# A change to a kernel

A Trainium2 kernel in raw Bass. Each change is traced through the code before it is run; then its result is given, and at the end why.

## The inputs

From the reference program:

~~~python
kernel_name = 'mk_perceiver_d4_seqx_r4_9edc8f'
~~~

The reference program's inputs, by name, type and shape:

~~~text
x: float32 [64, 32, 256]
ctx_1024: float32 [64, 257, 256]
fside_1x1xSxS2_0: float32 [1, 1, 32, 257]
mask_BxS2_ik0: int32 [64, 257]
mask_Bx1x1xS2_bf1: bool [64, 1, 1, 257]
L0_xattn_Wq_c: float32 [256, 256]
L0_xattn_bq_c: float32 [256]
L0_xattn_Wk_s: float32 [256, 256]
L0_xattn_bk_s: float32 [256]
L0_xattn_Wv_s: float32 [256, 256]
L0_xattn_bv_s: float32 [256]
L0_xattn_Wq_s: float32 [256, 256]
L0_xattn_bq_s: float32 [256]
L0_xattn_Wk_c: float32 [256, 256]
L0_xattn_bk_c: float32 [256]
L0_xattn_Wv_c: float32 [256, 256]
L0_xattn_bv_c: float32 [256]
L0_xattn_Wg: float32 [256, 512]
L0_xattn_bg: float32 [256]
L0_attn_w_q: float32 [256, 256]
L0_attn_w_k: float32 [256, 256]
L0_attn_w_v: float32 [256, 256]
L0_attn_w_o: float32 [256, 256]
L0_attn_b_o: float32 [256]
L0_ffn_ln_scale: float32 [256]
L0_ffn_ln_bias: float32 [256]
L0_ffn_attn_w: float32 [256, 256]
L0_ffn_attn_b: float32 [256]
L0_ffn_gate_w: float32 [8, 256]
L0_ffn_w1: float32 [8, 256, 1024]
L0_ffn_b1: float32 [8, 1024]
L0_ffn_w2: float32 [8, 1024, 256]
L0_ffn_b2: float32 [8, 256]
L0_ffn_next_w: float32 [256, 256]
L0_ffn_next_b: float32 [256]
L1_xattn_Wq: float32 [256, 256]
L1_xattn_bq: float32 [256]
L1_xattn_Wk: float32 [256, 256]
L1_xattn_bk: float32 [256]
L1_xattn_Wv: float32 [256, 256]
L1_xattn_bv: float32 [256]
L1_xattn_Wo: float32 [256, 256]
L1_xattn_bo: float32 [256]
L1_attn_Wq: float32 [512, 256]
L1_attn_bq: float32 [512]
L1_attn_Wk: float32 [512, 256]
L1_attn_bk: float32 [512]
L1_attn_Wv: float32 [512, 256]
L1_attn_bv: float32 [512]
L1_attn_Wo: float32 [256, 512]
L1_attn_bo: float32 [256]
L1_ffn_gamma: float32 [256]
L1_ffn_beta: float32 [256]
L1_ffn_w_q: float32 [2048, 256]
L1_ffn_keys: float32 [8, 64, 2, 128]
L1_ffn_key_in: float32 [4096, 256]
L1_ffn_key_out: float32 [4096, 256]
L2_xattn_Wq: float32 [256, 256]
L2_xattn_bq: float32 [256]
L2_xattn_Wk: float32 [256, 256]
L2_xattn_bk: float32 [256]
L2_xattn_Wv: float32 [256, 256]
L2_xattn_bv: float32 [256]
L2_xattn_Wo: float32 [256, 256]
L2_xattn_bo: float32 [256]
L2_attn_q_w: float32 [256, 256]
L2_attn_q_b: float32 [256]
L2_attn_k_w: float32 [256, 256]
L2_attn_k_b: float32 [256]
L2_attn_v_w: float32 [256, 256]
L2_attn_v_b: float32 [256]
L2_attn_o_w: float32 [256, 256]
L2_attn_o_b: float32 [256]
L2_ffn_router_w: float32 [8, 256]
L2_ffn_experts_bias: float32 [8]
L2_ffn_w1: float32 [8, 256, 512]
L2_ffn_w3: float32 [8, 256, 512]
L2_ffn_w2: float32 [8, 512, 256]
L2_ffn_sw1: float32 [1, 256, 512]
L2_ffn_sw3: float32 [1, 256, 512]
L2_ffn_sw2: float32 [1, 512, 256]
L3_xattn_Wq: float32 [256, 16, 16]
L3_xattn_Wk: float32 [256, 16, 16]
L3_xattn_Wv: float32 [256, 16, 16]
L3_xattn_Wo: float32 [16, 16, 256]
L3_attn_W_kqv: float32 [256, 768]
L3_attn_b_kqv: float32 [768]
L3_attn_W_proj: float32 [256, 256]
L3_attn_b_proj: float32 [256]
L3_attn_slopes: float32 [16]
L3_ffn_router_w: float32 [8, 256]
L3_ffn_router_bias: float32 [8]
L3_ffn_sw1: float32 [256, 512]
L3_ffn_sw3: float32 [256, 512]
L3_ffn_sw2: float32 [512, 256]
L3_ffn_ew1: float32 [8, 256, 256]
L3_ffn_ew2: float32 [8, 256, 256]
~~~

## The kernel

This version passes the check below. Parts that the changes do not touch are left out, as marked.

~~~python
from contextlib import ExitStack
import numpy as np
import concourse.bass as bass
from concourse import mybir
from concourse.alu_op_type import AluOpType as ALU
ACT = mybir.ActivationFunctionType
F32 = mybir.dt.float32
BF16 = mybir.dt.bfloat16
I32 = mybir.dt.int32
U8 = mybir.dt.uint8
U32 = mybir.dt.uint32
X = mybir.AxisListType.X
P = 128
D = 256
C = D // P
B = 64
S = 32
KEYS = 257
T = B * S
NT = T // P
BT = P // S
# ... lines 22 to 28 left out
def constant_tables():
# ... lines 30 to 62 left out
    where, at = {}, 0
    for name, a in parts.items():
        where[name] = (at, a.shape[1])
        at += a.shape[1]
    table = np.concatenate([np.asarray(a, np.float32) for a in parts.values()], axis=1)
    return np.ascontiguousarray(table), where, np.stack([lo, hi], axis=1).reshape(-1)
class Core:
    def __init__(self, nc, inputs, x_sb, const, where, packs):
        self.nc, self.inputs, self.x, self.const, self.where = nc, inputs, x_sb, const, where
        self.packs, self.loading = packs, set()
        self.pack_loaded = {n: nc.alloc_semaphore(f"pack_loaded{n}") for n in PACKED if n in SUBLAYERS}
        self.number, self.group, self.arenas = None, (), ()
        self.rows_flat = nc.dram_tensor("rows_by_expert", (REGION_BLOCKS * P, ROW), F32, kind="Internal").ap()
# ... lines 76 to 90 stand in the diff
            sp.dma_start(self.arenas[number % 2][:, 0:source.shape[1]], source).then_inc(self.pack_loaded[number], 16)
            self.loading.add(number)
    def load_packs(self, sp):
        for number in (self.number, self.number + 1):
            self.load_pack(sp, number)
    def clear_rows(self, sp):
        if self.number == CLEARED_IN:
            sp.dma_start(self.rows_by_expert,
                         self.inputs["zeros"].unsqueeze(0).broadcast_to([REGION_BLOCKS, P, ROW])).then_inc(
                             self.rows_cleared, 16)
    def wait_for_pack(self, engine):
        engine.wait_ge(self.pack_loaded[self.number], 16)
def semaphores(nc, tag, names):
    return {n: nc.alloc_semaphore(f"{tag}_{n}") for n in names.split()}
# ... lines 105 to 113 left out
def after(engine, sem, count, alone=False):
# ... lines 115 to 141 left out
def self_attention(core, tag, rope=False, alibi=False):
    nc = core.nc
    R, HH = 4, 2
    HE = HD + 1
    QA = 2 if rope else 1
    XA = QA + 1
    with ExitStack() as ctx:
        def sb(name, shape, dt=F32):
            return ctx.enter_context(nc.sbuf_tensor(f"{tag}_{name}", shape, dt))
        def ps(name, shape):
            return ctx.enter_context(nc.psum_tensor(f"{tag}_{name}", shape, F32))
# ... lines 153 to 156 left out
        pack = core.pack(tag)
        wt = {k: pack[k] for k in "qkvo"}
# ... lines 159 to 161 left out
        xn, xnT = sb("xn", [P, D]), sb("xnT", [P, 2, C, P])
# ... lines 163 to 176 left out
        ps_t = ps("ps_t", [P, 2, C, P])
        ps_qk = ps("ps_qk", [P, 2, C, P])
        ps_s = ps("ps_s", [P, R, 512])
        ps_o = ps("ps_o", [P, 512])[:, 0:R * 4 * HE].rearrange("p (r g e) -> p r g e", r=R, g=4)
        ps_y = ps_s[:, R - 1, P:P + D]
# ... lines 182 to 188 left out
        ident = core.table("ident")
# ... lines 190 to 402 left out
        def _(dve):
# ... lines 404 to 459 left out
            def add_output(i, n):
                dve.wait_ge(s["y_ready"], n)
                dve.wait_ge(s["x_biased"], n)
                nc.vector.tensor_tensor(core.x[:, i - 1, :], ps_y, x_plus_bo[:], ALU.add).then_inc(s["x_done"], 1)
# ... lines 464 to 486 left out
def cross_attention(core, tag, mask=None, mask_type=None):
    nc = core.nc
    K2 = KEYS - 1
    R, HH = 4, 2
    with ExitStack() as ctx:
        def sb(name, shape, dt=F32):
            return ctx.enter_context(nc.sbuf_tensor(f"{tag}_{name}", shape, dt))
# ... lines 494 to 500 stand in the diff
                     exp_ready inv_ready share_ready tail_share_ready probs_turned_1 probs_turned_2 probsT_1 probsT_2
                     shares_turned shares_kept o_ready o_with_last o_weighed oT_kept""".split()}
        pack = core.pack(tag)
# ... lines 504 to 511 stand in the diff
        k_tail = sb("k_tail", [P, C, B])
        v_tail, v_last = sb("v_tail", [P, C, B]), sb("v_last", [P, C, BT])
        kT = sb("kT", [P, BT, C, KEYS])
        v = sb("v", [P, BT, 2, D])
        scores = sb("scores", [P, BT, R, KEYS])
        bias = sb("bias", [P, BT, KEYS]) if mask else pack["bias"]
# ... lines 518 to 524 left out
        oT = sb("oT", [P, C, BT, S])
        x_plus_bo = sb("x_plus_bo", [P, D])
# ... lines 527 to 535 stand in the diff
        first_keys = (halves(ps_s[:, 0]), halves(ps_s[:, 2]), ps_kv[:])
        first_values = (halves(ps_s[:, 1]), halves(ps_s[:, 3]), halves(ps_p[:].rearrange("p r k -> p (r k)")))
# ... lines 538 to 541 left out
        ident = core.table("ident")
        block = ctx.enter_context(nc.Block())
        @block.sync
        def _(sp):
            context = core.inputs["ctx_T"].rearrange("(c p) (t b k) -> p t b c k", p=P, b=BT, k=KEYS)
            if mask:
                mask_rows = core.inputs[mask].rearrange("(t n) -> t n", n=BT * KEYS)
            def load_mask(i):
                sp.dma_start(mask_raw[:].rearrange("p b k -> p (b k)"),
                             mask_rows[bass.ds(i, 1), :].broadcast_to([P, BT * KEYS])).then_inc(s["mask_loaded"], 16)
            def load_context(i, b):
                sp.dma_start(ctx_sb[:, b], context[:, i, b, :, 0:K2]).then_inc(per_batch["ctx_loaded"][b], 16)
# ... lines 554 to 561 stand in the diff
                    load_mask(i)
                for b in range(BT):
                    wait(sp, per_batch["k_ready"][b], i)
                    wait(sp, per_batch["v_ready"][b], i)
                    load_context(i, b)
# ... lines 567 to 577 left out
        def _(pool):
            def put_tail_keys(i, n):
                after(pool, per_batch["scores_ready"][BT - 1], n - 1)
                nc.gpsimd.tensor_copy(kT[:, :, :, K2].rearrange("p b c -> p c b"),
                                      k_tail[:, :, bass.ds(i * BT, BT)]).then_inc(s["tail_put"], 1)
            def put_tail_values(i, n):
                after(pool, per_batch["o_with_last"][BT - 1], n - 1)
                nc.gpsimd.tensor_copy(v_last[:], v_tail[:, :, bass.ds(i * BT, BT)]).then_inc(s["tail_values_put"], 1)
# ... lines 586 to 603 left out
            def turn(i, first, last):
                n = i + 1
                for t in range(BT):
# ... lines 607 to 613 left out
                    if t == 0 and "bo" in rows:
                        after(pool, s["x_done"], n - 1)
                        nc.gpsimd.tensor_tensor(x_plus_bo[:], core.x[:, i, :], rows["bo"][:], ALU.add).then_inc(
# ... lines 617 to 622 left out
            pool.wait_ge(s["tail_keys"], 1)
            put_tail_keys(0, 1)
            mask_bias(1)
            pool.wait_ge(s["tail_values"], 1)
# ... lines 627 to 630 left out
        def _(pe):
            def turn_xn(n):
                after(pe, s["x_done"], n - 2)
                pe.wait_ge(s["xn_ready"], n)
                nc.tensor.transpose(ps_q[:, 0:P], xn[:, 0:P], ident)
                nc.tensor.transpose(ps_q[:, P:D], xn[:, P:D], ident).then_inc(s["xn_turned"], 1)
            def queries(n):
                pe.wait_ge(s["xnT_ready"], n)
                for oc in range(C):
                    for c in range(C):
# ... lines 641 to 670 stand in the diff
                if before:
# ... lines 672 to 678 stand in the diff
                b, n = at
                if before:
# ... lines 681 to 684 left out
                pe.wait_ge(s["tail_put"], n)
# ... lines 686 to 701 left out
            def turn_probs_2(at, before, draining):
# ... lines 703 to 708 left out
                for r in range(R):
                    last = nc.tensor.transpose((ps_p2 if draining else ps_p)[:, r, :], scores[:, b, r, P:K2], ident)
# ... lines 711 to 720 left out
            def outputs(at):
                b, n = at
                pe.wait_ge(per_batch["shares_kept"][b], n)
                pe.wait_ge(per_batch["v_kept"][b], n)
                pe.wait_ge(per_batch["probsT_2"][b], n)
                for c in range(C):
                    for kc in range(2):
                        for r in range(R):
                            of_pair = slice(32 * r, 32 * r + 32)
                            last = nc.tensor.matmul(
                                ps_out[of_pair, 64 * c:64 * c + 64], v[:, b, kc, c * P + 32 * r:c * P + 32 * r + 32],
                                probsT[:, b % 2, kc, r, 64 * c:64 * c + 64], start=(kc == 0), stop=(kc == 1),
                                skip_group_check=True, tile_position=(0, 32 * r))
                last.then_inc(per_batch["o_ready"][b], 1)
# ... lines 735 to 741 left out
            def turn(i, first, last):
                n = i + 1
                for t in range(BT):
# ... lines 745 to 748 left out
                    if ahead3:
                        keys(ahead3, ahead)
# ... lines 751 to 753 left out
                    turn_shares(now, before)
                    if not first and t == 0:
# ... lines 756 to 768 stand in the diff
            keys((1, 1), None, first_keys[1])
            queries(1)
            values((1, 1), None, first_values[1])
            keys((2, 1), None, first_keys[2])
            pe.wait_ge(s["tail_values"], 1)
            values((2, 1), None, first_values[2])
# ... lines 775 to 782 left out
        def _(act):
            def keep_xnT(n):
                act.wait_ge(s["xn_turned"], n)
                nc.scalar.copy(xnT[:].rearrange("p c n -> p (c n)"), ps_q).then_inc(s["xnT_ready"], 1)
            def keep_q(n):
                act.wait_ge(s["q_ready"], n)
                after(act, s["q_spread"], n - 1)
                for c in range(C):
# ... lines 791 to 793 left out
                    else:
# ... lines 795 to 801 stand in the diff
                                                    bias=cols["bk"][:, c:c + 1])
                    else:
# ... lines 804 to 810 stand in the diff
                act.wait_ge(per_batch["k_ready"][b], n)
                after(act, per_batch["scores_ready"][b], n - 1)
                for c in range(C):
                    if "bk" in cols:
                        last = nc.scalar.activation(kT[:, b, c, 0:K2], src[:, c, :], ACT.Identity,
# ... lines 816 to 827 left out
            def keep_probs(at, before2):
# ... lines 829 to 832 left out
                nc.scalar.copy(probsT[:, b % 2, 0], ps_p[:]).then_inc(per_batch["probsT_1"][b], 1)
            def keep_shares(at, before2):
# ... lines 835 to 838 left out
                nc.scalar.copy(shareT[:, b % 2].rearrange("p a n -> p (a n)"), ps_share).then_inc(
# ... lines 840 to 905 left out
                    last = nc.vector.tensor_tensor(v[:, b], src[:], rows["bv"][:].unsqueeze(1).broadcast_to(
                        [P, 2, D]), ALU.add)
# ... lines 908 to 982 left out
def complex_attention(core, tag):
    nc = core.nc
    E = 2 * D
# ... lines 986 to 988 left out
    with ExitStack() as ctx:
        def sb(name, shape, dt=F32):
            return ctx.enter_context(nc.sbuf_tensor(f"{tag}_{name}", shape, dt))
        def ps(name, shape):
            return ctx.enter_context(nc.psum_tensor(f"{tag}_{name}", shape, F32))
# ... lines 994 to 997 left out
        pack = core.pack(tag)
        wq, wk, wv, wo = (pack[k] for k in "qkvo")
        bq, bk, bv, bo = (pack["b" + k] for k in "qkvo")
# ... lines 1001 to 1006 left out
        xn, xnT = sb("xn", [P, D]), sb("xnT", [P, 2, C, P])
# ... lines 1008 to 1012 left out
        ps_t, ps_q, ps_z = ps("ps_t", [P, 512])[:, 0:D], ps("ps_q", [P, 512])[:, 0:D], ps("ps_z", [P, 512])[:, 0:D]
        ps_q = ps_q.rearrange("p (c n) -> p c n", c=C)
        ps_s, ps_y = ps("ps_s", [P, 512])[:, 0:S], ps("ps_y", [P, 512])[:, 0:D]
# ... lines 1016 to 1018 left out
        ident = core.table("ident")
# ... lines 1020 to 1108 left out
                nc.tensor.matmul(ps_s, core.table("ones")[0:1, :], bias_product[:], start=True, stop=False,
                                 skip_group_check=True)
# ... lines 1111 to 1244 left out
def gated_cross_attention(core, tag):
    nc = core.nc
    K2 = KEYS - 1
    scale = float(1.0 / np.sqrt(D))
    with ExitStack() as ctx:
        def sb(name, shape, dt=F32):
            return ctx.enter_context(nc.sbuf_tensor(f"{tag}_{name}", shape, dt))
        def ps(name):
            return ctx.enter_context(nc.psum_tensor(f"{tag}_{name}", [P, 512], F32))
# ... lines 1254 to 1259 left out
        wt = core.pack(tag)
        wg = wt["Wg"]
        cols = {k: wt[k] for k in ("bq_c", "bk_c", "bk_s", "bq_s", "bv_s_col")}
        rows = {k: wt[k] for k in ("bv_c", "bv_s", "bg")}
# ... lines 1264 to 1273 left out
        xn, xnT = sb("xn", [P, D]), sb("xnT", [P, C, P])
# ... lines 1275 to 1285 left out
        ps_t, ps_gate, ps_m, ps_x, ps_s1, ps_y, ps_v, ps_f = (ps(f"bank{k}") for k in range(8))
        ps_c2s, ps_probs = ps_t[:, D:2 * D], ps_f[:, D:2 * D]
        ps_q_bk, ps_k_bq = ps_v[:, D:D + 1], ps_v[0:1, D + 8:D + 8 + P]
        ident, ones = core.table("ident"), core.table("ones")
# ... lines 1290 to 1300 left out
            def load_context(i):
                for c in range(C):
                    sp.dma_start(ctx_sel[:, c, :], selected[:, i, c, :]).then_inc(s["ctx_loaded"], 16)
                for c in range(C):
                    sp.dma_start(ctxT[:, c].rearrange("p b k -> p (b k)"), by_feature[:, i, c, :]).then_inc(
                        s["ctx_loaded"], 16)
# ... lines 1307 to 1680 left out
def fixed_experts_ffn(core, tag):
    nc = core.nc
    E, HID = 8, 4 * D
    HC = HID // P
    U = NT // E
    N = U * P
    w = "L0_ffn_"
    with ExitStack() as ctx:
        def sb(name, shape, dt=F32):
            return ctx.enter_context(nc.sbuf_tensor(f"{tag}_{name}", shape, dt))
        def ps(name, shape):
            return ctx.enter_context(nc.psum_tensor(f"{tag}_{name}", shape, F32))
        s = semaphores(nc, tag, """w1_loaded w2_loaded w1_used w2_used ps_t_used flatT_ready
            xn2T_ready attn_ready xaT_ready out_ready eoT_ready y_ready y_kept gelu_ready x_done""")
        ln = [[semaphores(nc, f"{tag}_ln{a}{u}", LN_SEMS) for u in range(U)] for a in range(2)]
        turned = [nc.alloc_semaphore(f"{tag}_turned{u}") for u in range(U)]
        half_read = [nc.alloc_semaphore(f"{tag}_half_read{u}") for u in range(U)]
        flat_read = [nc.alloc_semaphore(f"{tag}_flat_read{u}") for u in range(U)]
        h_ready = [nc.alloc_semaphore(f"{tag}_h_ready{k}") for k in range(HC // 2)]
        h_kept = [nc.alloc_semaphore(f"{tag}_h_kept{k}") for k in range(HC // 2)]
        pack = core.pack(tag)
        attn_w, next_w, next_b = pack["attn_w"], pack["next_w"], pack["next_b"]
        cols = {k: pack[k] for k in ("ln_scale", "ln_bias", "attn_b")}
        w1, w2 = sb("w1", [P, C, HID]), sb("w2", [P, HC, D])
        b1, b2 = sb("b1", [P, HC]), sb("b2", [P, C])
        stats, mean, rstd = sb("stats", [P, 2, U, 6]), sb("mean", [P, 2, U, 2]), sb("rstd", [P, 2, U])
        flat, xn2 = sb("flat", [P, U, D]), sb("xn2", [P, U, D])
        flatT, xn2T, xaT = sb("flatT", [P, C, N]), sb("xn2T", [P, C, N]), sb("xaT", [P, C, N])
# ... lines 1709 to 1717 stand in the diff
        def _(sp):
            core.load_packs(sp)
            w1_by_expert = core.inputs[w + "w1"].rearrange("e (c p) n -> e p c n", p=P)
            w2_by_expert = core.inputs[w + "w2"].rearrange("e (c p) n -> e p c n", p=P)
            with sp.Fori(0, E) as e:
                wait(sp, s["w1_used"], e + 1)
                sp.dma_start(w1[:], w1_by_expert[e]).then_inc(s["w1_loaded"], 16)
                sp.dma_start(b1[:], core.inputs[w + "b1_col"][e]).then_inc(s["w1_loaded"], 16)
# ... lines 1726 to 1731 stand in the diff
                if ahead2:
                    for a in range(2):
                        for u in range(U):
# ... lines 1735 to 1738 left out
        def _(pe):
# ... lines 1740 to 1752 left out
            def projection(n):
                after(pe, s["xaT_ready"], n - 1)
                pe.wait_ge(half_read[U - 1], n)
# ... lines 1756 to 1789 left out
            def turn(e, now, ahead, ahead2):
# ... lines 1791 to 1803 left out
                    projection(e + 2)
# ... lines 1805 to 1810 stand in the diff
            act.sem_inc(s["w2_used"], 1)
# ... lines 1812 to 1822 left out
            def gelus(n):
# ... lines 1824 to 1832 left out
                act.wait_ge(h_kept[HC // 2 - 1], n)
# ... lines 1834 to 1911 left out
def normed_features(core, tag, xnT_all, router=None, prefetch=None):
    nc = core.nc
    E = 8
    with ExitStack() as ctx:
        def sb(name, shape, dt=F32):
            return ctx.enter_context(nc.sbuf_tensor(f"{tag}_{name}", shape, dt))
        def ps(name, shape):
            return ctx.enter_context(nc.psum_tensor(f"{tag}_{name}", shape, F32))
# ... lines 1920 to 1922 left out
        xn, xnT = sb("xn", [P, 2, D]), sb("xnT", [P, 2, C, P])
        ps_t = ps("ps_t", [P, 2, 512])[:, :, 0:C * P].rearrange("p k (c n) -> p k c n", c=C)
        if router:
            weights, bias_row, kind, gates = router
            rw, rb = sb("rw", [P, C, E]), sb("rb", [P, E])
            ps_r = ps("ps_r", [P, 2, 512])[:, :, 0:E]
# ... lines 1929 to 1938 left out
        ident = core.table("ident")
# ... lines 1940 to 2079 left out
def sorted_experts_ffn(core, tag, router, routed, shared, trailing, out=None):
    nc = core.nc
    E = 8
    RB = ROUTED_BLOCKS
    RING = 4
# ... lines 2085 to 2089 left out
    N = len(order)
# ... lines 2091 to 2093 left out
    with ExitStack() as ctx:
        def sb(name, shape, dt=F32):
            return ctx.enter_context(nc.sbuf_tensor(f"{tag}_{name}", shape, dt))
        def ps(name, shape):
            return ctx.enter_context(nc.psum_tensor(f"{tag}_{name}", shape, F32))
# ... lines 2099 to 2146 left out
        block_at, block_i = sb("block_at", [P, RB]), sb("block_i", [P, RB], I32)
        limit_at, slot, dump = sb("limit_at", [P, RB]), sb("slot", [P, RB]), sb("dump", [P, RB])
# ... lines 2149 to 2155 stand in the diff
        block = ctx.enter_context(nc.Block())
        def tiles(g):
# ... lines 2158 to 2167 left out
        def _(sp):
            sp.dma_start(rw[:], core.inputs[weights_name]).then_inc(s["weights_loaded"], 16)
            sp.dma_start(rb[:], core.rows(bias_name)).then_inc(s["weights_loaded"], 16)
# ... lines 2171 to 2176 stand in the diff
                at = sp.value_load(block_i[0:1, b:b + 1], min_val=0, max_val=REGION_BLOCKS - 1)
                sp.dma_start(xs[:, b % RING, :], rows_by_expert[bass.ds(at, 1)].rearrange("b p d -> p (b d)")).then_inc(
# ... lines 2179 to 2225 left out
        def _(pe):
# ... lines 2227 to 2245 left out
                last = nc.tensor.matmul(ps_r[:, at], core.table("ones"),
                                        earlier_in[:, tiles(g), :].rearrange("p t e -> p (t e)"), start=False, stop=True)
                if g == NG - 1:
                    last = nc.tensor.matmul(ps_r[:, COUNTS], core.table("ones"), earlier_in[:, NT, :], start=True,
                                            stop=True)
                last.then_inc(s["ranked"], 1)
            def turn_rows(n):
                which, i = order[n]
                if which == "routed":
                    pe.wait_ge(rows_loaded[i % RING], 16 * (i // RING + 1))
                    rows = xs[:, i % RING, :]
                else:
                    rows = xn_all[:, i, :]
# ... lines 2259 to 2288 left out
            def down(n, at):
                w = weights_of(n)
                HC = w.hidden // P
# ... lines 2292 to 2310 left out
            for n in range(N):
# ... lines 2312 to 2315 left out
                if n + 1 < N:
# ... lines 2317 to 2320 left out
                    ranks(n + 2)
# ... lines 2322 to 2327 stand in the diff
                act.wait_ge(s["xn_turned"], i + 1)
                after(act, s["logits_ready"], i - 1)
                nc.scalar.copy(xsT[:, i % 2].rearrange("p c n -> p (c n)"), ps_x[:, i % 2, 0:D]).then_inc(
                    s["xnT_ready"], 1)
            def keep_logits(i):
                act.wait_ge(s["logits_ready"], i + 1)
                nc.scalar.copy(logits[:, i, :], ps_logits[i % 2][:, 0:E]).then_inc(s["logits_kept"], 1)
                if kind == "sigmoid" and i % GT == GT - 1:
                    act.wait_ge(s["logits_kept"], i + 1)
                    nc.scalar.activation(e[:, tiles(i // GT)], logits[:, tiles(i // GT)], ACT.Exp, scale=-1.0).then_inc(
                        then["exp_ready"], 1)
            def keep_rowsT(n):
# ... lines 2340 to 2342 left out
                nc.scalar.copy(xsT[:, n % 2].rearrange("p c n -> p (c n)"), ps_x[:, n % 2, 0:D]).then_inc(
                    s["xsT_ready"], 1)
            def activate(n):
# ... lines 2346 to 2348 left out
                rows = hidden[:, n % 2, 0:w.hidden]
                if w.swiglu:
                    nc.scalar.activation(rows, ps_g[:, 0:w.hidden], ACT.Silu).then_inc(s["activated"], 1)
                else:
                    nc.scalar.activation(rows, ps_g[:, 0:w.hidden], ACT.Gelu).then_inc(s["hidden_ready"], 1)
# ... lines 2354 to 2434 left out
                step(nc.vector.tensor_tensor_scan(ends[:], core.table("ones")[:, 0:E], blocks[:], 0.0, ALU.mult,
                                                  ALU.add), "block_ends")
# ... lines 2437 to 2573 left out
PH = 8
NK = 64
K8 = 8
EN = PH * K8
def product_key_ffn(core, tag):
    nc = core.nc
    with ExitStack() as whole:
        def keep(name, shape, dt=F32):
            return whole.enter_context(nc.sbuf_tensor(f"{tag}_{name}", shape, dt))
        xnT_all = keep("xnT_all", [P, C, T])
# ... lines 2584 to 2586 left out
        units_loaded = nc.alloc_semaphore(f"{tag}_units_loaded")
        normed_and_folded(core, tag + "n", xnT_all, folded, norm_scale, norm_bias, key_in, key_out, units_loaded)
        chosen_units(core, tag + "u", xnT_all, folded, norm_scale, norm_bias, key_in, key_out, units_loaded)
def normed_and_folded(core, tag, xnT_all, folded, norm_scale, norm_bias, key_in, key_out, units_loaded):
    nc = core.nc
    QUADS = NT // 4
    with ExitStack() as ctx:
        def sb(name, shape, dt=F32):
            return ctx.enter_context(nc.sbuf_tensor(f"{tag}_{name}", shape, dt))
        def ps(name, shape):
            return ctx.enter_context(nc.psum_tensor(f"{tag}_{name}", shape, F32))
        s = semaphores(nc, tag, """xn_ready xn_turned bank_read
            keys_loaded gains_loaded folded_ready over_ready over_mean over_var over_rstd scale_ready shift_ready
            bias_ready""")
        w_q, keys = sb("w_q", [P, 2 * PH, D]), sb("keys", [P, 2 * PH, NK])
        gamma, beta = sb("gamma", [P, C]), sb("beta", [P, C])
        mean, rstd = core.next_mean, core.next_rstd
# ... lines 2604 to 2610 stand in the diff
        @block.sync
        def _(sp):
            w_q_rows = core.inputs["L1_ffn_w_q"].rearrange("(a p) d -> p a d", p=P)
            sp.dma_start(keys[:], core.inputs["L1_ffn_keys_by_dim"]).then_inc(s["keys_loaded"], 16)
            sp.dma_start(w_q[:], w_q_rows).then_inc(s["keys_loaded"], 16)
            sp.dma_start(gamma[:], core.inputs["L1_ffn_gamma_col"]).then_inc(s["gains_loaded"], 16)
            sp.dma_start(beta[:], core.inputs["L1_ffn_beta_col"]).then_inc(s["gains_loaded"], 16)
            sp.dma_start(key_in[:], core.inputs["L1_ffn_key_in_by_expert"].rearrange("(c p) j m -> p c j m", p=P)
# ... lines 2619 to 2624 stand in the diff
            nc.gpsimd.tensor_scalar(over_mean[:, :, 1], over_mean[:, :, 1], EPS, None, ALU.add).then_inc(
                s["over_var"], 1)
# ... lines 2627 to 2630 left out
        def _(pe):
            for i in range(NT):
# ... lines 2633 to 2639 stand in the diff
                for a in range(2 * PH):
                    last = nc.tensor.matmul(ps_f[:, c, a * NK:a * NK + NK], w_q[:, a, c * P:c * P + P],
                                            keys[:, a, :], start=True, stop=True)
                last.then_inc(s["folded_ready"], 1)
        @block.scalar
# ... lines 2645 to 2651 stand in the diff
        @block.vector
        def _(dve):
            def over_tokens(quad):
                dve.wait_ge(s["bank_read"], 4 * quad + 4)
                for c in range(C):
                    last = nc.vector.bn_stats(over[:, c, quad], xnT_all[:, c, quad * 512:quad * 512 + 512])
# ... lines 2658 to 2676 left out
def chosen_units(core, tag, xnT_all, folded, norm_scale, norm_bias, key_in, key_out, units_loaded):
    nc = core.nc
    J = NK // 2
    K = 8
    TC = NK // K
    JS = J // K
    W3 = 3
    with ExitStack() as ctx:
        def sb(name, shape, dt=F32):
            return ctx.enter_context(nc.sbuf_tensor(f"{tag}_{name}", shape, dt))
        def ps(name, shape):
            return ctx.enter_context(nc.psum_tensor(f"{tag}_{name}", shape, F32))
# ... lines 2689 to 2713 left out
        doubled = sb("doubled", [P, 3, 2, EN])
        ps_p = ps("ps_p", [P, 2, 512])[:, :, 0:TC * J].rearrange("p h (j n) -> p h j n", j=J)
# ... lines 2716 to 2722 stand in the diff
            return core.table("iota")[:, 0:n].unsqueeze(1).broadcast_to([P, TC, n])
        block = ctx.enter_context(nc.Block())
# ... lines 2725 to 2762 left out
        def _(pe):
# ... lines 2764 to 2766 left out
                after(pe, s["sim_kept"], tile)
# ... lines 2768 to 2774 left out
                after(pe, s["entries_kept"], tile)
# ... lines 2776 to 2778 left out
            def build_plane(tile, k):
# ... lines 2780 to 2782 left out
                for token in range(TC):
                    for half in range(2):
                        rows = slice(EN * half, EN * half + EN)
# ... lines 2786 to 2797 left out
            def outputs(tile, k):
                if k == 0:
                    pe.wait_ge(s["x_done"], tile + 1)
                pe.wait_ge(s["weighed"], tile * K + (k + 3))
                for j in range(JS):
                    last = nc.tensor.matmul(ps_y, units[:, k, j, :], key_out[:, JS * k + j, :],
                                            start=(k + j == 0), stop=(k == K - 1 and j == JS - 1))
                last.then_inc(s["step_done"], 1)
            def turn(t, par, ahead, choose, build, finish):
                for k in range(K):
# ... lines 2808 to 2815 left out
                        turn_entries(t + 2)
                    if finish:
# ... lines 2818 to 2823 stand in the diff
            def keep_similarities(tile):
                act.wait_ge(s["sim_ready"], tile + 1)
                after(act, s["place_ready"], tile)
                nc.scalar.copy(sim[:].rearrange("p a k -> p (a k)"), ps_sim[:].rearrange("p a k -> p (a k)")).then_inc(
                    s["sim_kept"], 1)
# ... lines 2829 to 2831 left out
            def keep_entries(tile, par):
# ... lines 2833 to 2838 left out
                last.then_inc(s["entries_kept"], 1)
            def keep_plane(tile, par, k):
# ... lines 2841 to 2843 left out
                nc.scalar.copy(
                    plane[:, par].rearrange("p j (h n) -> p h j n", h=2)[:, :, :, TC * k:TC * k + TC],
                    ps_p).then_inc(s["plane_kept"], 1)
# ... lines 2847 to 2867 left out
        def _(dve):
# ... lines 2869 to 2936 left out
                    dve.wait_ge(s["entries_kept"], tile + 1)
# ... lines 2938 to 2960 left out
            def add_outputs(tile):
                wait(dve, s["step_done"], tile * K + (K + 2))
                nc.vector.tensor_tensor(core.x[:, tile, :], core.x[:, tile, :], ps_y, ALU.add).then_inc(s["x_done"], 1)
# ... lines 2964 to 2983 left out
SUBLAYERS = range(12)
# ... lines 2985 to 2990 stand in the diff
    return [(k, kinds[k], w + ending.get(k, k)) for k in names.split()] + [
        ("o", "matrix", w + "o"), ("ctx_tail", "matrix", "ctx_tail")]
# ... lines 2993 to 3012 left out
def packed(d):
    where, used = {}, set()
    for tag, items in PACKS.items():
        at, arrays, where[tag] = 0, [], {}
        for key, kind, name in items:
# ... lines 3018 to 3030 left out
            rows = d[name].shape[0] if kind == "rows" else P
            if a.ndim == 3:
                def view(ap, c=a.shape[1], rows=rows):
                    return ap[0:rows].rearrange("p (c n) -> p c n", c=c)
            else:
                def view(ap):
                    return ap
# ... lines 3038 to 3044 left out
def perceiver(nc, inputs, where, packs, out):
    with ExitStack() as ctx:
        x_sb = ctx.enter_context(nc.sbuf_tensor("x_sb", [P, NT, D], F32))
        const = ctx.enter_context(nc.sbuf_tensor("const", [P, inputs["const"].shape[1]], F32))
        core = Core(nc, inputs, x_sb, const, where, packs)
        core.next_mean = ctx.enter_context(nc.sbuf_tensor("next_mean", [P, NT, 1], F32))
        core.next_rstd = ctx.enter_context(nc.sbuf_tensor("next_rstd", [P, NT, 1], F32))
        for group in GROUPS:
            numbers = [n for n in SUBLAYERS if n in group]
            with ExitStack() as arenas:
                width = max([inputs[PACKED[n] + "_pack"].shape[1] for n in numbers if n in PACKED], default=0)
                if width:
# ... lines 3057 to 3066 stand in the diff
    if n == 1:
        self_attention(core, "l0a")
# ... lines 3069 to 3092 left out
def laid_out(inputs):
    a = {k: np.asarray(v) for k, v in inputs.items()}
    table, where, rows = constant_tables()
# ... lines 3096 to 3111 left out
    context = a["ctx_1024"].transpose(2, 0, 1)
# ... lines 3113 to 3156 left out
    for items in PACKS.values():
        for key, kind, name in items:
            if name not in d:
                d[name] = a[name]
    packs = packed(d)
    return {k: np.ascontiguousarray(v) for k, v in d.items()}, where, packs
def kernel(**inputs):
# ... lines 3164 to 3166 left out
    arrays, where, packs = laid_out(inputs)
# ... lines 3168 to 3175 left out
~~~

## The check

Each version is built for the chip and then run in the instruction-level simulator with its race detector on. The run must end, and the outputs must be finite and agree with the reference within bounds. A version can fail by a data race, a semaphore race, a deadlock, NaN or inf, wrong values, a read of memory that it has not written, or a refusal by the build. The simulator fills memory that was never written with NaN and refuses most reads of bytes that still belong to an earlier tile.

## Change 1, to the kernel above

~~~diff
--- before.py
+++ after.py
@@ -76,15 +76,52 @@
         self.rows_by_expert = self.rows_flat.rearrange("(b p) d -> b p d", p=P)
         self.y_by_choice = nc.dram_tensor("y_by_choice", (DUMP + ROUTED_BLOCKS * P, D), F32, kind="Internal").ap()
         self.rows_cleared = nc.alloc_semaphore("rows_cleared")
+        self.context_loaded = {n: [nc.alloc_semaphore(f"context_loaded{n}_{b}") for b in range(BT)] for n in (3, 6, 9)}
+        self.tail_ready = {n: nc.alloc_semaphore(f"tail_ready{n}") for n in (3, 6, 9)}
     def table(self, name, rows=P):
         at, n = self.where[name]
         return self.const[0:rows, at:at + n]
+    def first_context(self, number):
+        where = self.arenas[(number + 1) % 2] if self.early_context is None else self.early_context
+        return where[:, 0:EARLY_CONTEXT].rearrange("p (b c k) -> p b c k", b=BT, c=C)
+    def load_first_context(self, sp):
+        number = self.number + 1
+        if number in self.context_loaded:
+            context = self.inputs["ctx_T"].rearrange("(c p) (t b k) -> p t b c k", p=P, b=BT, k=KEYS)
+            for b in range(BT):
+                sp.dma_start(self.first_context(number)[:, b], context[:, 0, b, :, 0:KEYS - 1]).then_inc(
+                    self.context_loaded[number][b], 16)
+    def tail_views(self, bank):
+        return bank[:, 256:256 + C * B], bank[:, 256 + C * B:256 + 2 * C * B]
+    def next_tail_projections(self, pe, bank):
+        number = self.number + 1
+        if number not in self.context_loaded:
+            return
+        nc, pack = self.nc, self.pack_of(number)
+        keys, values = self.tail_views(bank)
+        pe.wait_ge(self.pack_loaded[number], 16)
+        for oc in range(C):
+            for c in range(C):
+                nc.tensor.matmul(keys[:, oc * B:oc * B + B], pack["k"][:, c, oc * P:oc * P + P], pack["ctx_tail"][:, c, :],
+                                 start=(c == 0), stop=(c == C - 1))
+        for oc in range(C):
+            for c in range(C):
+                last = nc.tensor.matmul(values[:, oc * B:oc * B + B], pack["v"][:, c, oc * P:oc * P + P],
+                                        pack["ctx_tail"][:, c, :], start=(c == 0),
+                                        stop=(c == C - 1 and "bv" not in pack))
+            if "bv" in pack:
+                last = nc.tensor.matmul(values[:, oc * B:oc * B + B], pack["bv"][0:1, oc * P:oc * P + P],
+                                        self.table("ones", 1)[:, 0:B], start=False, stop=True)
+        last.then_inc(self.tail_ready[number], 1)
     def rows(self, name, n=P):
         a = self.inputs[name].rearrange("(a d) -> a d", a=1)
         return a.broadcast_to([n, a.shape[1]])
     def pack(self, tag):
         tile = self.arenas[self.number % 2]
         return {key: view(tile[:, at:at + n]) for key, (at, n, view) in self.packs[tag].items()}
+    def pack_of(self, number):
+        tile = self.arenas[number % 2]
+        return {key: view(tile[:, at:at + n]) for key, (at, n, view) in self.packs[PACKED[number]].items()}
     def load_pack(self, sp, number):
         if number in self.group and PACKED.get(number) and number not in self.loading:
             source = self.inputs[PACKED[number] + "_pack"]
@@ -494,7 +531,7 @@
         def ps(name, shape):
             return ctx.enter_context(nc.psum_tensor(f"{tag}_{name}", shape, F32))
         s = semaphores(nc, tag, LN_SEMS + """ xn_turned xnT_ready q_ready qT_ready q_spread
-            tail_keys_ready tail_keys tail_values_ready tail_values tail_put tail_values_put
+            tail_keys tail_values tail_put tail_values_put
             y_ready x_biased x_done mask_loaded mask_bias_ready""")
         per_batch = {k: [nc.alloc_semaphore(f"{tag}_{k}{b}") for b in range(BT)] for k in
                      """ctx_loaded k_ready kT_ready v_ready v_kept scores_ready bank_read biased_ready max_ready
@@ -504,8 +541,7 @@
         wt, wo = {k: pack[k] for k in "qkv"}, pack["o"]
         cols = {k: pack[k] for k in ("bq", "bk") if k in pack}
         rows = {k: pack[k] for k in ("bv", "bo") if k in pack}
-        ctx_tail = pack["ctx_tail"]
-        ctx_sb = sb("ctx_sb", [P, BT, C, K2])
+        ctx_sb, first_ctx = sb("ctx_sb", [P, BT, C, K2]), core.first_context(core.number)
         stats, mean, rstd = sb("stats", [P, 6]), sb("mean", [P, 2]), sb("rstd", [P, 1])
         xn, xnT, qT = sb("xn", [P, D]), sb("xnT", [P, C, P]), sb("qT", [P, C, P])
         q_by_half = sb("q_by_half", [P, C, BT, HH, S])
@@ -527,9 +563,9 @@
         ps_s = ps("ps_s", [P, R, 512])
         ps_kv = ps("ps_kv", [P, 2, K2])
         ps_p = ps("ps_p", [P, R, P])
-        ps_o, ps_x = ps("ps_o", [P, 512]), ps("ps_x", [P, 512])
+        ps_o, ps_x = core.pair_bank, ps("ps_x", [P, 512])
         ps_out, ps_share = ps_o[:, 0:P], ps_o[:, P:3 * P]
-        ps_kt, ps_vt = ps_o[:, 256:256 + C * B], ps_p[:].rearrange("p r k -> p (r k)")[:, 0:C * B]
+        ps_kt, ps_vt = core.tail_views(ps_o)
         ps_q, ps_y = ps_x[:, 0:D], ps_x[:, D:2 * D]
         def halves(bank):
             return bank.rearrange("p (a k) -> p a k", a=2)
@@ -554,8 +590,6 @@
             core.load_pack(sp, core.number)
             if mask:
                 load_mask(0)
-            for b in range(BT):
-                load_context(0, b)
             with sp.Fori(1, NT) as i:
                 if mask:
                     wait(sp, s["mask_bias_ready"], i)
@@ -641,30 +675,21 @@
                         last = nc.tensor.matmul(ps_q[:, oc * P:oc * P + P], wt["q"][:, c, oc * P:oc * P + P],
                                                 xnT[:, c, :], start=(c == 0), stop=(c == C - 1))
                 last.then_inc(s["q_ready"], 1)
-            def tail_projections():
-                for oc in range(C):
-                    for c in range(C):
-                        last = nc.tensor.matmul(ps_kt[:, oc * B:oc * B + B], wt["k"][:, c, oc * P:oc * P + P],
-                                                ctx_tail[:, c, :], start=(c == 0), stop=(c == C - 1))
-                last.then_inc(s["tail_keys_ready"], 1)
-                for oc in range(C):
-                    for c in range(C):
-                        last = nc.tensor.matmul(ps_vt[:, oc * B:oc * B + B], wt["v"][:, c, oc * P:oc * P + P],
-                                                ctx_tail[:, c, :], start=(c == 0),
-                                                stop=(c == C - 1 and "bv" not in rows))
-                    if "bv" in rows:
-                        last = nc.tensor.matmul(ps_vt[:, oc * B:oc * B + B], rows["bv"][0:1, oc * P:oc * P + P],
-                                                core.table("ones", 1)[:, 0:B], start=False, stop=True)
-                last.then_inc(s["tail_values_ready"], 1)
+            def context_of(at):
+                b, n = at
+                return first_ctx[:, b] if isinstance(n, int) and n == 1 else ctx_sb[:, b]
             def keys(at, scored, dst=ps_keys):
                 b, n = at
-                pe.wait_ge(per_batch["ctx_loaded"][b], n * 16)
+                if isinstance(n, int) and n == 1:
+                    pe.wait_ge(core.context_loaded[core.number][b], 16)
+                else:
+                    pe.wait_ge(per_batch["ctx_loaded"][b], (n - 1) * 16)
                 if scored:
                     pe.wait_ge(per_batch["bank_read"][scored[0]], scored[1])
                 for oc in range(C):
                     for c in range(C):
                         last = nc.tensor.matmul(dst[:, oc, :], wt["k"][:, c, oc * P:oc * P + P],
-                                                ctx_sb[:, b, c, :], start=(c == 0), stop=(c == C - 1))
+                                                context_of(at)[:, c, :], start=(c == 0), stop=(c == C - 1))
                 last.then_inc(per_batch["k_ready"][b], 1)
             def values(at, before, dst=ps_kv):
                 b, n = at
@@ -672,7 +697,7 @@
                     pe.wait_ge(per_batch["v_kept"][before[0]], before[1])
                 for kc in range(2):
                     for c in range(C):
-                        last = nc.tensor.matmul(dst[:, kc, :], ctx_sb[:, b, c, kc * P:kc * P + P],
+                        last = nc.tensor.matmul(dst[:, kc, :], context_of(at)[:, c, kc * P:kc * P + P],
                                                 wt["v"][:, c, :], start=(c == 0), stop=(c == C - 1))
                 last.then_inc(per_batch["v_ready"][b], 1)
             def score(at, before, projected):
@@ -756,13 +781,12 @@
                         tile_output(n - 1, n)
                     if ahead3:
                         values(ahead3, ahead2)
-                    outputs(now)
                     if ahead2:
                         score(ahead2, ahead, ahead3)
+                    outputs(now)
                     if not last and t == 1:
                         queries(n + 1)
             core.wait_for_pack(pe)
-            tail_projections()
             keys((0, 1), None, first_keys[0])
             values((0, 1), None, first_values[0])
             turn_xn(1)
@@ -795,7 +819,7 @@
                         last = nc.scalar.copy(qT[:, c, :], ps_q[:, c * P:c * P + P])
                 last.then_inc(s["qT_ready"], 1)
             def keep_tail_keys():
-                act.wait_ge(s["tail_keys_ready"], 1)
+                act.wait_ge(core.tail_ready[core.number], 1)
                 for c in range(C):
                     if "bk" in cols:
                         last = nc.scalar.activation(k_tail[:, c, :], ps_kt[:, c * B:c * B + B], ACT.Identity,
@@ -804,7 +828,6 @@
                         last = nc.scalar.copy(k_tail[:, c, :], ps_kt[:, c * B:c * B + B])
                 last.then_inc(s["tail_keys"], 1)
             def keep_tail_values():
-                act.wait_ge(s["tail_values_ready"], 1)
                 nc.scalar.copy(v_tail[:].rearrange("p c b -> p (c b)"), ps_vt).then_inc(s["tail_values"], 1)
             def keep_keys(at, src=ps_keys):
                 b, n = at
@@ -1709,9 +1732,8 @@
         hT = sb("hT", [P, HC, N])
         eoT = sb("eoT", [P, C, N])
         y = sb("y", [P, U, D])
-        ps_t, ps_a = ps("ps_t", [P, 4, P]), ps("ps_a", [P, C, N])
-        ps_h = ps("ps_h", [P, HC // 2, 2, N])
-        ps_e, ps_y = ps("ps_e", [P, C, N]), ps("ps_y", [P, U, D])
+        ps_t, ps_h, ps_e = ps("ps_t", [P, 4, P]), ps("ps_h", [P, HC // 2, 2, N]), ps("ps_e", [P, C, N])
+        ps_a, ps_y = core.pair_bank[:].rearrange("p (c n) -> p c n", c=C), ps("ps_y", [P, U, D])
         ident = core.table("ident")
         block = ctx.enter_context(nc.Block())
         @block.sync
@@ -1726,6 +1748,7 @@
                 wait(sp, s["w2_used"], e + 1)
                 sp.dma_start(w2[:], w2_by_expert[e]).then_inc(s["w2_loaded"], 16)
                 sp.dma_start(b2[:], core.inputs[w + "b2_col"][e]).then_inc(s["w2_loaded"], 16)
+            core.load_first_context(sp)
         @block.gpsimd
         def _(pool):
             def turn(e, now, ahead, ahead2):
@@ -1805,6 +1828,7 @@
                 if now:
                     next_projection(e + 1)
             staged_tiles(pe, turn, E)
+            core.next_tail_projections(pe, core.pair_bank)
         @block.scalar
         def _(act):
             act.sem_inc(s["w1_used"], 1)
@@ -2149,7 +2173,8 @@
         filled = sb("filled", [P, RB])
         home, home_u = sb("home", [P, RB]), sb("home_u", [P, RB], U32)
         ps_x, ps_g, ps_u = ps("ps_x", [P, 2, 512]), ps("ps_g", [P, 512]), ps("ps_u", [P, 512])
-        ps_h, ps_d, ps_l, ps_r = ps("ps_h", [P, 512]), ps("ps_d", [P, 512]), ps("ps_l", [P, 512]), ps("ps_r", [P, 512])
+        ps_h, ps_d, ps_r = ps("ps_h", [P, 512]), ps("ps_d", [P, 512]), ps("ps_r", [P, 512])
+        ps_l = core.pair_bank if core.number + 1 in core.context_loaded else ps("ps_l", [P, 512])
         ps_logits = [ps_l, ps_d]
         COUNTS = slice(NT * E, NT * E + E)
         ident = core.table("ident")
@@ -2171,6 +2196,7 @@
             ws.load(sp, shared[0])
             wr.load(sp, routed[0])
             core.load_packs(sp)
+            core.load_first_context(sp)
             sp.wait_ge(s["blocks_ready"], 1)
             sp.wait_ge(s["scattered"], 16 * 2 * NT)
             def load_rows(b):
@@ -2322,6 +2348,8 @@
             turn_hidden(N - 1)
             down(N - 2, at[N - 2])
             down(N - 1, at[N - 1])
+            pe.wait_ge(s["logits_kept"], NT)
+            core.next_tail_projections(pe, core.pair_bank)
         @block.scalar
         def _(act):
             def keep_xnT(i):
@@ -2604,7 +2632,8 @@
         over, over_mean, over_rstd = sb("over", [P, C, QUADS, 6]), sb("over_mean", [P, C, 2]), sb("over_rstd", [P, C])
         shift = sb("shift", [P, C])
         xn = sb("xn", [P, 4, D])
-        ps_t = ps("ps_t", [P, 4, 512])[:, :, 0:C * P].rearrange("p k (c n) -> p k c n", c=C)
+        ps_t = [bank[:, 0:C * P].rearrange("p (c n) -> p c n", c=C)
+                for bank in (ps("ps_t0", [P, 512]), ps("ps_t1", [P, 512]), ps("ps_t2", [P, 512]), core.pair_bank)]
         ps_f = ps("ps_f", [P, C, 2 * PH * NK])
         ident = core.table("ident")
         block = ctx.enter_context(nc.Block())
@@ -2619,6 +2648,7 @@
                          ).then_inc(units_loaded, 16)
             sp.dma_start(key_out[:], core.inputs["L1_ffn_key_out_by_expert"]).then_inc(units_loaded, 16)
             core.load_packs(sp)
+            core.load_first_context(sp)
         @block.gpsimd
         def _(pool):
             wait(pool, s["over_mean"], C)
@@ -2633,7 +2663,7 @@
                 pe.wait_ge(s["xn_ready"], i + 1)
                 after(pe, s["bank_read"], i - 3)
                 for c in range(C):
-                    last = nc.tensor.transpose(ps_t[:, i % 4, c, :], xn[:, i % 4, c * P:c * P + P], ident)
+                    last = nc.tensor.transpose(ps_t[i % 4][:, c, :], xn[:, i % 4, c * P:c * P + P], ident)
                 last.then_inc(s["xn_turned"], 1)
             pe.wait_ge(s["keys_loaded"], 32)
             for c in range(C):
@@ -2645,7 +2675,7 @@
         def _(act):
             for i in range(NT):
                 act.wait_ge(s["xn_turned"], i + 1)
-                nc.scalar.copy(xnT_all[:, :, i * P:i * P + P], ps_t[:, i % 4]).then_inc(s["bank_read"], 1)
+                nc.scalar.copy(xnT_all[:, :, i * P:i * P + P], ps_t[i % 4]).then_inc(s["bank_read"], 1)
             for c in range(C):
                 act.wait_ge(s["folded_ready"], c + 1)
                 nc.scalar.copy(folded[:, c, :], ps_f[:, c, :])
@@ -2716,7 +2746,7 @@
         ps_u = ps("ps_u", [P, 2, JS, P])
         ps_y = ps("ps_y", [P, 512])[:, 0:D]
         ps_sim = ps("ps_sim", [P, 2, 512])
-        ps_e = ps("ps_e", [P, 4, P])
+        ps_e = core.pair_bank[:].rearrange("p (k n) -> p k n", k=4)
         ident = core.table("ident")
         iota8 = core.table("iota")[:, 0:K8]
         def iota(n):
@@ -2818,6 +2848,8 @@
                         outputs(t, k)
             similarities(0)
             all_turns(pe, turn)
+            pe.wait_ge(s["entries_kept"], NT)
+            core.next_tail_projections(pe, core.pair_bank)
         @block.scalar
         def _(act):
             act.sem_inc(s["activated"], 2)
@@ -2985,6 +3017,7 @@
 CLEARED_IN = 1
 PACKED = {0: "l0x", 1: "l0a", 2: "l0f", 3: "l1x", 4: "l1a", 6: "l2x", 7: "l2a", 9: "l3x", 10: "l3a"}
 GROUPS = (range(0, 5), range(5, 12))
+EARLY_CONTEXT = BT * C * (KEYS - 1)
 def cross_pack(w, names="q k v bq bk bv bo"):
     kinds = dict(q="matrix", k="matrix", v="matrix", bq="column", bk="column", bv="row", bo="row")
     ending = dict(q="Wq_T", k="Wk_T", v="Wv_T")
@@ -3057,10 +3090,18 @@
                     core.arenas = [arenas.enter_context(nc.sbuf_tensor(f"weights{numbers[0]}_{k}", [P, width], F32))
                                    for k in range(2)]
                 core.group = numbers
+                core.early_context = None
+                if numbers and numbers[0] == 0:
+                    core.early_context = arenas.enter_context(nc.sbuf_tensor("early_context", [P, EARLY_CONTEXT], F32))
+                pair = ExitStack()
                 for n in numbers:
                     core.number = n
+                    if n + 1 in core.context_loaded:
+                        core.pair_bank = pair.enter_context(nc.psum_tensor(f"pair_bank{n}", [P, 512], F32))
                     with nc.cleanup_on_exit():
                         sublayer(core, n, out)
+                    if n in core.context_loaded:
+                        pair.close()
 def sublayer(core, n, out):
     if n == 0:
         gated_cross_attention(core, "l0x")
~~~

### Trace

1. Hunks in order.
   - Core: semaphores `context_loaded` (3x4) and `tail_ready` (3); `first_context`, `load_first_context`, `tail_views`, `next_tail_projections`, `pack_of`.
   - Cross attention: two semaphores dropped, `ctx_tail` dropped, `first_ctx` added; `ps_o = core.pair_bank`; `ps_vt` moves from the `ps_p` bank to columns 384:512 of `ps_o`; the loop-0 context loads go; `tail_projections` goes; `keys`/`values` select the buffer with `context_of`; `score` moves above `outputs`; `keep_tail_values` loses its wait.
   - Fixed experts: `ps_a` on the pair bank, context load, tail projections.
   - Sorted experts: `ps_l` on the pair bank, same calls, wait on `logits_kept`.
   - Normed/folded: fourth `ps_t` bank is the pair bank; context load.
   - Chosen units: `ps_e` on the pair bank; wait on `entries_kept`.
   - Driver: `EARLY_CONTEXT`, `early_context`, the `pair` stack.

2. PSUM count. Each partition has 8 banks of 2 KiB. Fixed experts: U = 16/8 = 2, N = 256; `ps_t` 1, `ps_h` 4x2x256 fp32 = 4, `ps_e` 1, `ps_y` 1, pair 1: 8. Cross: 4+1+1+1+pair = 8. Sorted as number 8: `ps_x` 2, g, u, h, d, r, pair = 8; as number 11, `12 in core.context_loaded` is false and `ps_l` is its own: 8. Normed: 3 + pair + `ps_f` 2x1024 fp32 = 4: 8. Chosen: 2+2+1+2+pair = 8. It fits everywhere.

3. Lifetime of the pair bank. n=2 enters it, n=3 closes; n=5/6 and n=8/9 reuse the same stack object, which can be entered again after `close()`. It is entered before the sublayer and outlives it, so the nested tensors are released first.

4. Which buffer holds the first context? Width is 4*2*256 = 2048 columns. Number 3: `early_context`, its own 8 KiB. Number 6: loaded while number is 5, into `arenas[(6+1)%2]` = arena 1; pack 6 is in arena 0 and 5 has no pack. Number 9: loaded in 8, arena 0; pack 9 in arena 1; 8 has no pack. The arena is wide enough: a cross pack has q, k, v, o at 512 each plus `ctx_tail` 128.

5. Could pack 7 overwrite arena 1 during number 6? The printed start of cross's sync queue calls only `core.load_pack(sp, core.number)`. Lines after the loop are left out; a load placed there would follow the waits `k_ready[b] >= i` and `v_ready[b] >= i` up to i = 15, which cover the last read of `first_ctx` at n = 1. No overwrite shows.

6. Context counts. Prologue keys (0,1), (1,1), (2,1) and the first turn's (3,1) have n = 1 and wait `context_loaded[..][b] >= 16`, one DMA each. First turn t=1: ahead3 = (0,2), wait `(n - 1) * 16` = 16; the sync loop's i=1 load posts 16. Middle n=8: 112, after seven loads. Last n=16: 240, after fifteen. WAR at i=2: the load follows `k_ready >= 2` and `v_ready >= 2`, the n=2 reads. Does `isinstance(n, int)` hold for (3,1)? The first turn is distinguished by `first`; its call is left out, and the prologue passes integers. With an integer i the first-tile selection is right; loop values start at n=2 and take the other branch properly.

7. Is the pack there before the early projections? `pe.wait_ge(self.pack_loaded[number], 16)` precedes the reads; `core.load_packs(sp)` in 2, 5 and 8 loads number+1. `pack_of(3)` takes arena 1, the same as `pack` would. The keys write columns 256:384 and values 384:512 of one bank. Groups run one after another; each `start` clears bits, not data, as the Trainium skill's PSUM page says, so finished keys stay. The `bv` matmul with start=False follows its own group directly.

8. Old readers of the pair bank. Chosen: `keep_entries` increments `entries_kept` once per tile, and PE waits 16. Sorted: `keep_logits` increments once per i, and PE waits 16 before writing; other uses of `ps_l` in left-out lines are not visible. Fixed: no new wait. `projection(n)` itself uses `after(pe, s["xaT_ready"], n - 1)`, so `xaT_ready` marks the `ps_a` reads. By names, the last unit's experts use `xaT`, derived from the attention result, so PE has waited beyond that read before the end of `staged_tiles`. The exact waits are left out; the dependence supports order. Normed to chosen: separate blocks, with no tail in the first.

9. Cross readers. `keep_tail_keys` waits `tail_ready >= 1`, posted by the last values matmul, which completes after the keys since PE matmuls complete in order. `keep_tail_values` has no wait; PE's tail writes belong to the preceding sublayer's Block, and `keep_tail_keys` ahead of it on ACT would also cover it. `ps_vt` now shares a bank with `ps_share` and `ps_out`; does PE write there while ACT reads? `pe.wait_ge(s["tail_values"], 1)` stays in the prologue, before any turn calls `turn_shares` or `outputs`. The keys' columns 256:384 overlap `ps_share` at 128:384; `score` waits `tail_put`, which Pool posts after `tail_keys`. Closed.

10. The swap of `score` and `outputs`. Could `score(ahead2)` need something that follows `outputs(now)`? `keys(ahead3, ahead)` already waits `bank_read[ahead]` earlier in the same turn, and `values(ahead3, ahead2)` already waits `v_kept[ahead2]`; neither can depend on outputs(now). At t=2, ahead2 = (0,n+1) needs `tail_put` n+1, which needs `scores_ready[3]` n, posted at t=1, and queries(n+1), also issued at t=1. Pool's and DVE's order of these against output work is left out.

11. Data of the swap. `v[:, b]` for ahead3 was last read by outputs(now-1), a turn earlier and ahead of that `values`, so `v_ready` still implies that read. `probsT[:, b % 2]` reuse goes through `keep_probs(at, before2)`, whose parameter points to an explicit older-batch wait; its lines are left out. `outputs` has its three input waits still.

12. Removed items. `tail_keys_ready` and `tail_values_ready` lose both post and wait. The ACT read of `bk` is ordered through `tail_ready`, posted after PE saw the pack. Space grows 8 KiB only in the first group; no total can be formed.

13. Weighing. No printed line gives a fault. The remaining doubt lies in the score/outputs order against unseen Pool and DVE queues (a deadlock), then an unseen reader of a pair bank. The riskiest new access is the ACT read of `ps_vt` in the bank PE then writes, closed by `pe.wait_ge(s["tail_values"], 1)`. The forecast is a pass.

Verdict before the run: it passes the check (chance of passing: 77 in 100).

### Result

The version passed the check.

## Why change 1 passed

A near version read memory that it had not written, or went out of bounds:

~~~text
RuntimeError: Attempt to read data for psum tensor l1x_ps_o (id: 22) accessed memory that's potentially conflicting with
  - l0f_ps_a (line 1715, 
~~~

From that version to this one (the hunks that bear on the fault; 7 others are left out):

~~~diff
--- before.py
+++ after.py
@@ -564,5 +564,5 @@
         ps_kv = ps("ps_kv", [P, 2, K2])
         ps_p = ps("ps_p", [P, R, P])
-        ps_o, ps_x = ps("ps_o", [P, 512]), ps("ps_x", [P, 512])
+        ps_o, ps_x = core.pair_bank, ps("ps_x", [P, 512])
         ps_out, ps_share = ps_o[:, 0:P], ps_o[:, P:3 * P]
         ps_kt, ps_vt = core.tail_views(ps_o)
@@ -1734,5 +1734,5 @@
         y = sb("y", [P, U, D])
         ps_t, ps_h, ps_e = ps("ps_t", [P, 4, P]), ps("ps_h", [P, HC // 2, 2, N]), ps("ps_e", [P, C, N])
-        ps_a, ps_y = ps("ps_a", [P, C, N]), ps("ps_y", [P, U, D])
+        ps_a, ps_y = core.pair_bank[:].rearrange("p (c n) -> p c n", c=C), ps("ps_y", [P, U, D])
         ident = core.table("ident")
         block = ctx.enter_context(nc.Block())
@@ -1829,5 +1829,5 @@
                     next_projection(e + 1)
             staged_tiles(pe, turn, E)
-            core.next_tail_projections(pe, ps_a[:].rearrange("p c n -> p (c n)"))
+            core.next_tail_projections(pe, core.pair_bank)
         @block.scalar
         def _(act):
@@ -3092,8 +3094,13 @@
                 if numbers and numbers[0] == 0:
                     core.early_context = arenas.enter_context(nc.sbuf_tensor("early_context", [P, EARLY_CONTEXT], F32))
+                pair = ExitStack()
                 for n in numbers:
                     core.number = n
+                    if n + 1 in core.context_loaded:
+                        core.pair_bank = pair.enter_context(nc.psum_tensor(f"pair_bank{n}", [P, 512], F32))
                     with nc.cleanup_on_exit():
                         sublayer(core, n, out)
+                    if n in core.context_loaded:
+                        pair.close()
 def sublayer(core, n, out):
     if n == 0:
~~~

The change could most easily have broken where the tail projections cross from one sublayer to the next. PE computes them in the sublayer before, and ACT copies them to `k_tail` and `v_tail` in cross attention. The near version wrote them into `l0f_ps_a`, a tensor opened in the fixed experts' own `ExitStack` and gone when it ended. Cross attention then read `ps("ps_o", [P, 512])`, and the message names that pair: a read of `l1x_ps_o` conflicts with `l0f_ps_a`. The rule is the check's, shown by the message: most reads of bytes that still belong to an earlier tensor are refused, even where the address matches.

Here `core.pair_bank = pair.enter_context(...)` opens one tensor before sublayer n. `ps_a`, the argument of `next_tail_projections` and cross attention's `ps_o` are all that tensor, and `pair.close()` comes only once `n in core.context_loaded`, after the reader. Data order rests on `act.wait_ge(core.tail_ready[core.number], 1)`, and PE's reuse of the bank on `pe.wait_ge(s["tail_values"], 1)`. The near version's handovers into numbers 6 and 9 are not printed; if they too went through a tensor of the earlier sublayer, they would likely be refused likewise.

On a chip. No chip run of this version is shown, and a pass in the simulator leaves that open.

The trace in hindsight. The forecast was right. Step 3 decides it: the pair bank "outlives" the sublayer and closes after n=3. It states the lifetime but not why it matters, namely that writer and reader must be the same tensor. Step 3's "same stack object" holds only for n=5/6 and n=8/9 with each other: `pair = ExitStack()` runs once per group, so n=2/3 has its own. The recounts agree: 8 banks in each sublayer, 2048 columns of context, waits 16, 112 and 240. Step 5 rested on the left-out end of the sync queue, step 8 on the left-out expert waits and other `ps_l` users, step 10 on Pool's and DVE's order, and step 11 on `keep_probs`. The pass settles those doubts for the simulator only.

To carry over. When one sublayer leaves PSUM results for the next, check that writer and reader use the same tensor and that its context closes only after the last read, besides checking the semaphore between them.
